# A change to a kernel

A Trainium2 kernel in Tile for eight cores. Each change is traced through the code before it is run; then its result is given, and at the end why.

## The inputs

From the reference program:

~~~python
kernel_name = 'mk_adaln_d2_jaxref_r8_f3b044'
~~~

The reference program's inputs, by name, type and shape, before any split over the cores:

~~~text
L0_attn_x: bfloat16 [32, 256, 128]
L0_attn_W_qkv: bfloat16 [384, 128]
L0_attn_b_qkv: bfloat16 [384]
L0_attn_W_out: bfloat16 [128, 128]
L0_attn_b_out: bfloat16 [128]
L0_ffn_Wr: bfloat16 [128, 8]
L0_ffn_W1: bfloat16 [8, 128, 512]
L0_ffn_W2: bfloat16 [8, 512, 128]
L0_c: bfloat16 [32, 128]
L0_wmod: bfloat16 [128, 768]
L1_attn_ln_scale: bfloat16 [128]
L1_attn_ln_bias: bfloat16 [128]
L1_attn_wq: bfloat16 [128, 128]
L1_attn_wk: bfloat16 [128, 128]
L1_attn_wv: bfloat16 [128, 128]
L1_ffn_rms_w: bfloat16 [128]
L1_ffn_gate_w: bfloat16 [8, 128]
L1_ffn_W1: bfloat16 [8, 128, 512]
L1_ffn_b1: bfloat16 [8, 512]
L1_ffn_W2: bfloat16 [8, 512, 128]
L1_ffn_b2: bfloat16 [8, 128]
L1_c: bfloat16 [32, 128]
L1_wmod: bfloat16 [128, 768]
~~~

## The kernel

This version passes the check below. Parts that the changes do not touch are left out, as marked.

~~~python
import math
import numpy as np
import concourse.bass as bass
from concourse.kernels.custom_comms.operand import DstId, remote_transfer
from concourse.libnrt import TRN2_NUM_CORES_PER_NODE, PhysicalAddress, logical_to_physical_core_id
from concourse.replica_groups import get_dma_mask_from_physical
from concourse import bass_isa, mybir
F32 = mybir.dt.float32
F16 = mybir.dt.float16
BF16 = mybir.dt.bfloat16
U32 = mybir.dt.uint32
ALU = mybir.AluOpType
ACT = mybir.ActivationFunctionType
AX = mybir.AxisListType
NSEQ = 4
SHIFT = 60.0
SC0 = 8 ** -0.5
SC1 = 128 ** -0.5
CORES = ("core_a", "core_b", "hbm")
def input_shard_spec():
    return {
        "L0_attn_x": (CORES, None, None),
        "L0_c": (CORES, None),
        "L1_c": (CORES, None),
    }
def _consts():
    slope = 2.0 ** (-0.5 * np.arange(16))
    ch = np.float16(slope * math.sqrt(8.0)).astype(np.float32)
# ... lines 29 to 42 left out
def kernel(tc, ins, outs):
# ... lines 44 to 48 left out
    qk_d = nc.inline_tensor(np.stack([qc_np, kc_np], 1).astype(f16), name="c_qk")
    diag_np = np.zeros((128, 16, 128), f16)
    diag_np[np.arange(128), :, np.arange(128)] = -ch
    diag_d = nc.inline_tensor(diag_np, name="c_diag")
    rel_d = nc.inline_tensor(rel_np.astype(f16), name="c_rel")
    iota_d = nc.inline_tensor(np.tile(np.arange(8, dtype=np.float32), (128, 1)), name="c_iota")
    from contextlib import ExitStack
    with ExitStack() as es:
        cst = es.enter_context(tc.tile_pool(name="cst", bufs=1))
        sb = es.enter_context(tc.tile_pool(name="sb", bufs=2))
        big = es.enter_context(tc.tile_pool(name="big", bufs=2))
        dram = es.enter_context(tc.tile_pool(name="dram", bufs=1, space=bass.MemoryType.DRAM))
        ps_s = es.enter_context(tc.tile_pool(name="ps_s", bufs=2, space=bass.MemoryType.PSUM))
        ps_w = es.enter_context(tc.tile_pool(name="ps_w", bufs=1, space=bass.MemoryType.PSUM))
        ps_f = es.enter_context(tc.tile_pool(name="ps_f", bufs=3, space=bass.MemoryType.PSUM))
        ps_o = es.enter_context(tc.tile_pool(name="ps_o", bufs=1, space=bass.MemoryType.PSUM))
        ps_y = es.enter_context(tc.tile_pool(name="ps_y", bufs=1, space=bass.MemoryType.PSUM))
        def work(dtype=F32, shape=(128, 512), pool=None):
            pool = pool or ps_w
            return pool.tile(list(shape), dtype, tag="w", name="w")
        def run(stages):
            live = [[b, i, g, n, b, e, 0] for i, (g, n, b, e) in enumerate(stages)]
            while live:
                one = min(live, key=lambda v: v[:2])
                _, _, g, n, b, e, k = one
                if next(g, "end") == "end":
                    live.remove(one)
                    continue
                one[6] = k + 1
                one[0] = min(b + (e - b) * (k + 1) / n, e - 1e-3)
        crow = cst.tile([8, 128], F32, name="crow")
        c_bf = cst.tile([8, 128], BF16, name="c_bf")
        nc.sync.dma_start(out=c_bf[0:4, :], in_=ins["L0_c"][:, :])
        nc.sync.dma_start(out=c_bf[4:8, :], in_=ins["L1_c"][:, :])
        eye32 = cst.tile([128, 128], F32, name="eye32")
        nc.scalar.dma_start(out=eye32[:], in_=eye_d[:, :])
        xbf = cst.tile([128, NSEQ, 2, 128], BF16, name="xbf")
        nc.sync.dma_start(out=xbf[:, 0], in_=ins["L0_attn_x"][0].rearrange("(j p) d -> p j d", p=128))
        wmod = cst.tile([128, 2, 768], BF16, name="wmod")
        nc.scalar.dma_start(out=wmod[:, 0], in_=ins["L0_wmod"][:, :])
        wq_raw = cst.tile([128, 4, 128], BF16, name="wq_raw")
        nc.sync.dma_start(out=wq_raw[:, 0:3], in_=ins["L0_attn_W_qkv"][:, :].rearrange("(c p) d -> p c d", p=128))
        bq_bc = cst.tile([128, 384], BF16, name="bq_bc")
        nc.scalar.dma_start(out=bq_bc[:], in_=ins["L0_attn_b_qkv"][:].partition_broadcast(128))
        nc.sync.dma_start(out=wq_raw[:, 3], in_=ins["L0_attn_W_out"][:, :])
        qkaug = [cst.tile([128, 2, 2, 512], F16, name=f"qkaug_{i}") for i in range(3)]
        nc.scalar.dma_start(out=qkaug[0][:], in_=qk_d[:, :, :, :])
        rel2 = cst.tile([128, 2, 128], F16, name="rel2")
        nc.sync.dma_start(out=rel2[:, 0], in_=rel_d[:, :])
        nc.sync.dma_start(out=rel2[:, 1], in_=rel_d[:, :])
        nc.sync.dma_start(out=xbf[:, 1:NSEQ], in_=ins["L0_attn_x"][1:NSEQ].rearrange("s (j p) d -> p (s j) d", p=128))
        diag = cst.tile([128, 16, 128], F16, name="diag")
        nc.scalar.dma_start(out=diag[:], in_=diag_d[:, :, :])
        bo_bc = cst.tile([128, 128], BF16, name="bo_bc")
        wr = cst.tile([128, 8], BF16, name="wr")
        iota8 = cst.tile([128, 8], F32, name="iota8")
        wff = [cst.tile([128, 8192], BF16, name=f"wff_{l}") for l in range(2)]
        w1 = [w[:, 0:4096].rearrange("p (e f) -> p e f", e=8) for w in wff]
        w2 = [w[:, 4096:8192].rearrange("p (e c d) -> p e c d", e=8, c=4) for w in wff]
        every = wff[0][:].rearrange("p (r s f) -> p r s f", r=8, s=NSEQ)
        wqkv1 = cst.tile([128, 3, 128], BF16, name="wqkv1")
        lnw_bc = cst.tile([128, 2, 128], BF16, name="lnw_bc")
        rmsw_bc = cst.tile([128, 128], BF16, name="rmsw_bc")
        gw_raw = cst.tile([128, 128], BF16, name="gw_raw")
        b1p = cst.tile([128, 512], BF16, name="b1p")
        b2p = cst.tile([128, 128], BF16, name="b2p")
        def load_ffn(l):
            for e in range(0, 8, 2):
                nc.sync.dma_start(out=w1[l][:, e:e + 2], in_=ins[f"L{l}_ffn_W1"][e:e + 2].rearrange("e d f -> d e f"))
                for ee in (e, e + 1):
                    nc.sync.dma_start(out=w2[l][:, ee], in_=ins[f"L{l}_ffn_W2"][ee].rearrange("(c p) d -> p c d", p=128))
        def load0():
            nc.sync.dma_start(out=bo_bc[:], in_=ins["L0_attn_b_out"][:].partition_broadcast(128))
            nc.sync.dma_start(out=wr[:], in_=ins["L0_ffn_Wr"][:, :])
            nc.sync.dma_start(out=iota8[:], in_=iota_d[:, :])
            nc.sync.dma_start(out=wmod[:, 1], in_=ins["L1_wmod"][:, :])
            load_ffn(0)
        def load1():
            for i, n in enumerate(("wq", "wk", "wv")):
                nc.sync.dma_start(out=wqkv1[:, i], in_=ins[f"L1_attn_{n}"][:, :])
# ... lines 129 to 138 left out
        qbd = [cst.tile([128, 16, 256], F16, name=f"qbd_{i}") for i in range(3)]
        nc.vector.memset(qbd[0][:].bitcast(U32), 0)
        epsv = cst.tile([128, 4], F32, name="epsv")
# ... lines 142 to 144 left out
        kxs = [cst.tile([128, 1], F16, name=f"kxs_{i}") for i in range(3)]
        for i in range(3):
            nc.vector.memset(kxs[i][:], 0.0)
        sc32 = cst.tile([128, 128], F32, name="sc32")
        nc.vector.memset(sc32[:], 0.0)
        vaug = [cst.tile([128, 2, 16, 9], F16, name=f"vaug_{i}") for i in range(3)]
# ... lines 151 to 154 left out
        maskpad = [cst.tile([128, 2, 128], F16, name=f"maskpad_{i}") for i in range(2)]
        nc.scalar.preload_act_table_set("natural_log_exp_and_others")
        def late_setup():
            nc.gpsimd.tensor_copy(out=qkaug[2][:], in_=qkaug[0][:])
            yield
            nc.gpsimd.memset(qbd[2][:], 0.0)
            yield
            for i in range(2):
                nc.gpsimd.memset(maskpad[i][:], 0.0)
            yield
        nc.vector.tensor_copy(out=crow[:], in_=c_bf[:])
        ce = cst.tile([8, 128], F32, name="ce")
        nc.scalar.activation(out=ce[:], in_=crow[:], func=ACT.Exp, scale=-1.0)
        nc.vector.tensor_scalar(out=ce[:], in0=ce[:], scalar1=1.0, scalar2=None, op0=ALU.add)
        nc.vector.reciprocal(out=ce[:], in_=ce[:])
        nc.vector.tensor_tensor(out=sc32[0:8, :], in0=crow[:], in1=ce[:], op=ALU.mult)
        eye16 = cst.tile([128, 128], F16, name="eye16")
        nc.vector.tensor_copy(out=eye16[:], in_=eye32[:])
        eyeb = cst.tile([128, 128], BF16, name="eyeb")
        nc.vector.tensor_copy(out=eyeb[:], in_=eye32[:])
        pt = work()
        nc.tensor.transpose(out=pt[:, 0:128], in_=sc32[:], identity=eye32[:])
        scT = cst.tile([128, 2, 8], F16, name="scT")
        scT32 = cst.tile([128, 8], F32, name="scT32")
        nc.vector.tensor_copy(out=scT32[:], in_=pt[:, 0:8])
        nc.vector.tensor_copy(out=scT[:, 0], in_=scT32[:])
        nc.vector.tensor_tensor(out=scT[:, 1], in0=scT32[:], in1=scT[:, 0], op=ALU.subtract)
        modT = cst.tile([128, 6, 4], F32, name="modT")
        gbc0 = cst.tile([128, NSEQ, 2, 128], F32, name="gbc0")
        mb1 = cst.tile([128, NSEQ, 6, 128], F32, name="mb1")
        pm = work(shape=(128, 6, 4))
        for j in range(6):
            for hl in range(2):
                nc.tensor.matmul(out=pm[:, j], lhsT=wmod[:, 0, 128 * j:128 * j + 128], rhs=scT[:, hl, 0:4], start=(hl == 0), stop=(hl == 1))
        nc.vector.tensor_copy(out=modT[:], in_=pm[:])
        for j in (1, 4):
            nc.vector.tensor_scalar(out=modT[:, j], in0=modT[:, j], scalar1=1.0, scalar2=None, op0=ALU.add)
        def mod_rows(l):
            mrow = sb.tile([4, 6, 128], F32, name="mrow", bufs=1)
            for hf in range(2):
                p = work(F32, (128, 384))
                for hl in range(2):
                    nc.tensor.matmul(out=p[:4], lhsT=scT[:, hl, 4 * l:4 * l + 4], rhs=wmod[:, l, 384 * hf:384 * hf + 384], start=(hl == 0), stop=(hl == 1))
                nc.vector.tensor_copy(out=mrow[:, 3 * hf:3 * hf + 3], in_=p[:4].rearrange("p (j d) -> p j d", j=3))
                yield
            gv = mrow[:, 2:6:3]
            sg = sb.tile([4, 2, 128], F32, name="sg", bufs=1)
            nc.vector.tensor_scalar(out=sg[:], in0=gv, scalar1=0.0, scalar2=0.5, op0=ALU.is_ge, op1=ALU.subtract)
            av = sb.tile([4, 2, 128], F32, name="av", bufs=1)
            nc.scalar.activation(out=av[:], in_=gv, func=ACT.Abs, scale=2.0)
            nc.vector.scalar_tensor_tensor(out=gv, in0=av[:], scalar=0.5, in1=sg[:], op0=ALU.max, op1=ALU.mult)
            yield
            dr = dram.tile([4, 768], F32, name=f"dr_{l}")
            if l == 1:
                nc.vector.tensor_scalar(out=mrow[:, 1:6:3], in0=mrow[:, 1:6:3], scalar1=1.0, scalar2=None, op0=ALU.add)
            nc.sync.dma_start(out=dr[:, :], in_=mrow[:].rearrange("p j d -> p (j d)"))
            yield
            if l == 0:
                for a in range(2):
                    nc.sync.dma_start(out=gbc0[:, :, a], in_=dr[:, 256 + 384 * a:384 + 384 * a].partition_broadcast(128))
            else:
                for s in range(NSEQ):
                    nc.sync.dma_start(out=mb1[:, s].rearrange("p j d -> p (j d)"), in_=dr[s, :].partition_broadcast(128))
            yield
        wT = cst.tile([128, 4, 128], BF16, name="wT")
        pw = work(BF16, (128, 4, 128))
        for i in range(4):
            nc.tensor.transpose(out=pw[:, i], in_=wq_raw[:, i], identity=eyeb[:])
        nc.vector.tensor_copy(out=wT[:], in_=pw[:])
        gwT = cst.tile([128, 8], BF16, name="gwT")
        xs = cst.tile([128, NSEQ, 2, 128], F32, name="xs")
        rinv_all = cst.tile([128, 2, NSEQ, 2, 16], F32, name="rinv_all")
        out_sb = cst.tile([128, NSEQ, 2, 128], BF16, name="out_sb")
        kTs = [cst.tile([128, 4, 256], F16, name=f"kT_{i}") for i in range(3)]
        xrs = [cst.tile([128, 2, 128], F32, name=f"xr_{i}") for i in range(3)]
        wos = [cst.tile([128, 128], F16, name=f"wo_{i}") for i in range(3)]
        ov = out[:, :, :].rearrange("(r s) (j p) d -> p r s j d", r=8, p=128)
        def send(cc, seqs):
            node = TRN2_NUM_CORES_PER_NODE
            phys = [[logical_to_physical_core_id(lg, nd, trn_type="TRN2") for lg in range(node)] for nd in range(4)]
            same = all(p == phys[0] for p in phys)
            for arm in tc.SwitchCoreId([mybir.EngineType.Pool], n=node if same else 4 * node):
# ... lines 237 to 240 left out
                if r == 0:
                    cc.wait_entry_barrier(synchronizes=[every])
                for s in seqs:
                    if r:
                        mask = get_dma_mask_from_physical(arm.pa.phys, dst)
                        cc.remote_dma_fused([remote_transfer(dst_ids=[DstId(rid=to.rid, pnc=to.pnc)], dma_engine_mask=mask, remote_sem=cc.sems[s].sem, src=out_sb[:, s].rearrange("p j d -> p (j d)"), dst=every[:, r, s])])
                    else:
                        n = sum(get_dma_mask_from_physical(phys[nd][lg + o], dst).bit_count() for o in range(1, 8))
                        cc.wait_inc(cc.sems[s], n, acquire=[every[:, :, s]])
        def store(seqs):
            for s in seqs:
                nc.sync.dma_start(out=ov[:, 0, s], in_=out_sb[:, s])
                for j in range(2):
                    nc.sync.dma_start(out=ov[:, 1:8, s, j], in_=every[:, 1:8, s, 128 * j:128 * j + 128])
        def norm(x, eps_col, dtype, name, t):
            st = sb.tile([128, 2, 6], F32, name=t + "st")
            mv = sb.tile([128, 2, 2], F32, name=t + "mv")
            for j in range(2):
                nc.vector.bn_stats(out=st[:, j], in_=x[:, j])
            for j in range(2):
                nc.vector.bn_aggr(out=mv[:, j], in_=st[:, j])
            rs = sb.tile([128, 2], F32, name=t + "rs")
            nc.scalar.activation(out=rs[:], in_=mv[:, :, 1], func=ACT.Ln, bias=epsv[:, eps_col:eps_col + 1], scale=1.0)
            nc.scalar.activation(out=rs[:], in_=rs[:], func=ACT.Exp, scale=-0.5)
            z = sb.tile([128, 2, 128], dtype, name=t + name, bufs=1 if t == "a" else 2)
            for j in range(2):
                nc.vector.tensor_scalar(out=z[:, j], in0=x[:, j], scalar1=mv[:, j, 0:1], scalar2=rs[:, j:j + 1], op0=ALU.subtract, op1=ALU.mult)
            return z
        def transp(z, dtype, pool):
            p = work(dtype, (128, 2, 128), pool)
            for j in range(2):
                nc.tensor.transpose(out=p[:, j], in_=z[:, j], identity=(eye32 if dtype == F32 else eye16)[:])
            return p
        def bc2(ap):
            return ap.unsqueeze(1).broadcast_to([128, 2, 128])
        def put_q(l, s):
            i = (4 * l + s) % 3
            aug = qkaug[i]
            pq = work(F16, (128, 4, 256))
            for g in range(4):
                for j in range(2):
                    nc.tensor.transpose(out=pq[:, g, 128 * j:128 * j + 128], in_=aug[:, 0, j, 128 * g:128 * g + 128], identity=eye16[:])
            qv = qbd[i][:].rearrange("p (g r) t -> p g r t", r=4)
            if l == 0 and s < 2:
                for r in range(4):
                    nc.vector.tensor_copy(out=qv[32 * r:32 * r + 32, :, r], in_=pq[32 * r:32 * r + 32])
            else:
                qT = sb.tile([128, 4, 256], F16, name="qT", bufs=1)
                nc.vector.tensor_copy(out=qT[:], in_=pq[:])
                for r in range(4):
                    nc.sync.dma_start(out=qv[32 * r:32 * r + 32, :, r], in_=qT[32 * r:32 * r + 32])
        def prep(l, s):
            x = xbf[:, s] if l == 0 else xs[:, s]
            i = (4 * l + s) % 3
            if l == 0:
                z = norm(x, 0, F16, "z16", "a")
                yield
                p = transp(z, F16, ps_w)
                hT = sb.tile([128, 256], F16, name="hT")
                nc.vector.tensor_scalar(out=hT[:].rearrange("p (j t) -> p j t", j=2), in0=p[:], scalar1=modT[:, 1, s:s + 1], scalar2=modT[:, 0, s:s + 1], op0=ALU.mult, op1=ALU.add)
                yield
                wqkv, bias = wT[:, 0:3].rearrange("p a d -> p (a d)"), bq_bc
            else:
                z = norm(x, 0, F32, "z32", "a")
                yield
                h = sb.tile([128, 2, 128], F32, name="ah", bufs=1)
# ... lines 307 to 311 left out
                xn = sb.tile([128, 2, 128], F32, name="axn", bufs=1)
                nc.gpsimd.tensor_tensor(out=xn[:], in0=z2[:], in1=bc2(lnw_bc[:, 0]), op=ALU.mult)
                xn16 = sb.tile([128, 2, 128], F16, name="xn16")
                nc.gpsimd.tensor_tensor(out=xn16[:], in0=xn[:], in1=bc2(lnw_bc[:, 1]), op=ALU.add)
                yield
                p = transp(xn16, F16, ps_w)
                hT = sb.tile([128, 256], F16, name="hT")
                nc.vector.tensor_copy(out=hT[:].rearrange("p (j t) -> p j t", j=2), in_=p[:])
                yield
                wqkv, bias = wqkv1[:].rearrange("p a d -> p (a d)"), None
            aug = qkaug[i]
            va = vaug[i]
            if l == 1 and s < 3:
                nc.gpsimd.memset(aug[:, 1].rearrange("p j (h c) -> p (j h) c", c=32)[:, :, 9:13], 0.0)
            for j in range(2):
                p = work(F32, (128, 384))
                nc.tensor.matmul(out=p[:], lhsT=hT[:, 128 * j:128 * j + 128], rhs=wqkv, start=True, stop=True)
                for a in range(3):
                    src = p[:, 128 * a:128 * a + 128].rearrange("p (h c) -> p h c", c=8)
                    if a < 2:
                        dst = aug[:, a, j].rearrange("p (h c) -> p h c", c=32)[:, :, 0:8]
                    else:
                        dst = va[:, j, :, 0:8]
# ... lines 335 to 339 left out
            sq = sb.tile([128, 2, 2, 16, 8], F32, name="sq", bufs=1)
            first = l == 0 and s == 0
            for a in (1, 0):
                for j in range(2):
                    v = aug[:, a, j].rearrange("p (h c) -> p h c", c=32)[:, :, 0:8]
                    (nc.vector if first and a == 1 else nc.gpsimd).tensor_tensor(out=sq[:, a, j], in0=v, in1=v, op=ALU.mult)
                yield
            n2 = sb.tile([128, 2, 2, 16], F32, name="n2")
            for a in (1, 0):
                nc.vector.tensor_reduce(out=n2[:, a], in_=sq[:, a], axis=AX.X, op=ALU.add)
            km = sb.tile([128, 16], F32, name="km")
            nc.vector.tensor_tensor(out=km[:], in0=n2[:, 1, 0], in1=n2[:, 1, 1], op=ALU.max)
            yield
            pm = work(F32, (128, 2, 128))
            nc.tensor.transpose(out=pm[:16, 0], in_=km[:], identity=eye32[:])
            kx = kxs[i]
            nc.vector.tensor_reduce(out=kx[:16], in_=pm[:16, 0], axis=AX.X, op=ALU.max)
            yield
            nc.tensor.matmul(out=pm[:, 1, 0:16], lhsT=kx[:].broadcast_to([128, 128]), rhs=eye16[:, 0:16], start=True, stop=True)
            kmx = pm[:, 1, 0:16]
            mm = sb.tile([128, 2, 16], F32, name="mm")
            nc.vector.tensor_tensor(out=mm[:], in0=n2[:, 0], in1=kmx.unsqueeze(1).broadcast_to([128, 2, 16]), op=ALU.mult)
            nc.vector.tensor_scalar(out=mm[:], in0=mm[:], scalar1=1e-12, scalar2=None, op0=ALU.max)
            yield
            nc.scalar.activation(out=mm[:], in_=mm[:], func=ACT.Ln)
            nc.scalar.activation(out=mm[:], in_=mm[:], func=ACT.Exp, scale=0.5)
            scl = SC0 if l == 0 else SC1
            nc.vector.tensor_scalar(out=aug[:, 0].rearrange("p j (h c) -> p j h c", c=32)[:, :, :, 8], in0=mm[:], scalar1=-1.0, scalar2=SHIFT / scl, op0=ALU.mult, op1=ALU.add)
            yield
            pk = work(F16, (128, 4, 256))
            for g in range(4):
                for j in range(2):
                    nc.tensor.transpose(out=pk[:, g, 128 * j:128 * j + 128], in_=aug[:, 1, j, 128 * g:128 * g + 128], identity=eye16[:])
            nc.vector.tensor_copy(out=kTs[i][:], in_=pk[:])
            yield
            put_q(l, s)
            yield
            if l == 0:
                nc.gpsimd.tensor_tensor(out=wos[i][:], in0=wT[:, 3], in1=gbc0[:, s, 0], op=ALU.mult)
                bo = sb.tile([128, 128], F32, name="bo")
                nc.gpsimd.tensor_tensor(out=bo[:], in0=bo_bc[:], in1=gbc0[:, s, 0], op=ALU.mult)
                nc.gpsimd.tensor_tensor(out=xrs[i][:], in0=x, in1=bc2(bo[:]), op=ALU.add)
            else:
                nc.gpsimd.tensor_tensor(out=xrs[i][:], in0=xn16[:], in1=bc2(mb1[:, s, 2]), op=ALU.mult)
                nc.gpsimd.tensor_tensor(out=xrs[i][:], in0=xrs[i][:], in1=x, op=ALU.add)
            yield
        def core(l, s):
            x = xs[:, s]
            i = (4 * l + s) % 3
            kT, qb, va = kTs[i], qbd[i], vaug[i]
            scl = SC0 if l == 0 else SC1
            po = ps_o.tile([128, 2, 16, 9], F32, name="po")
            for h in range(16):
                g = h // 4
                S = ps_s.tile([128, 2, 256], F32, name="S")
                nb = l == 0
                for kb in range(2):
                    nc.tensor.matmul(out=S[:, kb], lhsT=kT[:, g, 128 * kb:128 * kb + 128], rhs=qb[:, h], start=(kb == 0), stop=(kb == 1 and not nb), skip_group_check=True)
                if nb:
                    nc.tensor.matmul(out=S[:].rearrange("p a b -> p (a b)").rearrange("p (n f) -> p n f", f=128)[:, 0:4:3, :], lhsT=diag[:, h], rhs=rel2[:], start=False, stop=True, skip_group_check=True)
                P = big.tile([128, 2, 256], BF16, name="P", bufs=4)
                nc.scalar.activation(out=P[:], in_=S[:], func=ACT.Exp, scale=scl)
                for qi in range(2):
                    for kb in range(2):
                        nc.tensor.matmul(out=po[:, qi, h], lhsT=P[:, kb, 128 * qi:128 * qi + 128], rhs=va[:, kb, h], start=(kb == 0), stop=(kb == 1), skip_group_check=True)
                yield
            rv = rinv_all[:, l, s]
            nc.vector.reciprocal(out=rv, in_=po[:, :, :, 8])
            o = sb.tile([128, 2, 128], F16, name="o")
            for j in range(2):
                nc.vector.tensor_tensor(out=o[:, j].rearrange("p (h c) -> p h c", c=8), in0=po[:, j, :, 0:8], in1=rv[:, j].unsqueeze(2).broadcast_to([128, 16, 8]), op=ALU.mult)
            yield
            if l == 0:
                p = transp(o, F16, ps_w)
                oT = sb.tile([128, 2, 128], F16, name="oT")
                nc.vector.tensor_copy(out=oT[:], in_=p[:])
                yield
                p = work(F32, (128, 2, 128))
                for j in range(2):
                    nc.tensor.matmul(out=p[:, j], lhsT=oT[:, j], rhs=wos[i][:], start=True, stop=True)
                nc.vector.tensor_tensor(out=x, in0=p[:], in1=xrs[i][:], op=ALU.add)
            else:
                t = sb.tile([128, 2, 128], F32, name="at", bufs=1)
                nc.gpsimd.tensor_tensor(out=t[:], in0=o[:], in1=bc2(mb1[:, s, 2]), op=ALU.mult)
                nc.gpsimd.tensor_tensor(out=x, in0=xrs[i][:], in1=t[:], op=ALU.add)
            yield
        def router(h32, h16, w, lg):
            hlo = sb.tile([128, 256], F16, name="hlo")
            nc.gpsimd.tensor_tensor(out=hlo[:], in0=h32[:].rearrange("p j t -> p (j t)"), in1=h16[:], op=ALU.subtract)
            pl = work(F32, (128, 2, 8), ps_f)
            for j in range(2):
                nc.tensor.matmul(out=pl[:, j], lhsT=h16[:, 128 * j:128 * j + 128], rhs=w[:], start=True, stop=False)
                nc.tensor.matmul(out=pl[:, j], lhsT=hlo[:, 128 * j:128 * j + 128], rhs=w[:], start=False, stop=True)
            nc.vector.tensor_copy(out=lg[:], in_=pl[:])
        def diagonals(gate):
            dg = big.tile([128, 2, 8, 128], F16, name="dg")
            for e in range(8):
                for j in range(2):
                    nc.gpsimd.tensor_scalar(out=dg[:, j, e], in0=eye16[:], scalar1=gate[:, j, e:e + 1], scalar2=1.0, op0=ALU.mult, op1=ALU.mult)
            return dg
        def ffn0(s):
# ... lines 441 to 444 left out
            h32 = sb.tile([128, 2, 128], F32, name="h32")
            nc.vector.tensor_scalar(out=h32[:], in0=p[:], scalar1=modT[:, 4, s:s + 1], scalar2=modT[:, 3, s:s + 1], op0=ALU.mult, op1=ALU.add)
            yield
            h16 = sb.tile([128, 256], F16, name="h16")
            nc.scalar.copy(out=h16[:], in_=h32[:].rearrange("p j t -> p (j t)"))
            yield
            def route():
                lg = sb.tile([128, 2, 8], F32, name="lg")
                router(h32, h16, wr, lg)
                yield
                mx = sb.tile([128, 2, 8], F32, name="mx")
                ix = sb.tile([128, 2, 8], U32, name="ix")
# ... lines 457 to 460 left out
                ixf = sb.tile([128, 2, 2], F32, name="ixf")
                nc.vector.tensor_copy(out=ixf[:], in_=ix[:, :, 0:2])
                ww = sb.tile([128, 2, 2], F32, name="ww")
                dd = sb.tile([128, 2], F32, name="dd")
                nc.vector.tensor_tensor(out=dd[:], in0=mx[:, :, 1], in1=mx[:, :, 0], op=ALU.subtract)
                nc.scalar.activation(out=dd[:], in_=dd[:], func=ACT.Exp)
                sm = sb.tile([128, 2], F32, name="sm")
# ... lines 468 to 471 left out
                g1 = sb.tile([128, 2, 8], F32, name="g1")
                g2 = sb.tile([128, 2, 8], F32, name="g2")
                gate = sb.tile([128, 2, 8], F32, name="gate")
# ... lines 475 to 482 left out
            y = ps_y.tile([128, 2, 128], F32, name="y")
            ysb = []
            def combine(ep, first, last):
                for e in range(2):
                    for j in range(2):
                        nc.tensor.matmul(out=y[:, j], lhsT=dg[:, j, 2 * ep + e], rhs=ysb[ep][:, j, e], start=(first and e == 0 and j == 0), stop=last, skip_group_check=True)
            done = 0
            for ep in range(4):
                Y = work(F32, (128, 2, 2, 128), ps_f)
                for e1 in range(2):
                    e = 2 * ep + e1
                    for c2 in range(2):
                        zt = work(F32, (128, 2, 256), ps_f)
                        for cc in range(2):
                            c = c2 * 2 + cc
                            nc.tensor.matmul(out=zt[:, cc], lhsT=w1[0][:, e, 128 * c:128 * c + 128], rhs=h16[:], start=True, stop=True, skip_group_check=True)
                        hid = big.tile([128, 2, 256], F16, name="hid", bufs=4)
                        if c2 == 0:
                            nc.scalar.activation(out=hid[:], in_=zt[:], func=ACT.Relu)
                        else:
                            nc.vector.tensor_scalar(out=hid[:], in0=zt[:], scalar1=0.0, scalar2=None, op0=ALU.max)
                        for cc in range(2):
                            c = c2 * 2 + cc
                            for j in range(2):
                                nc.tensor.matmul(out=Y[:, j, e1], lhsT=hid[:, cc, 128 * j:128 * j + 128], rhs=w2[0][:, e, c], start=(e1 == 0 and c == 0 and j == 0), stop=(c == 3), skip_group_check=True)
                        yield
                        if dg is None:
                            dg = next(rt)
                ys = big.tile([128, 2, 2, 128], F16, name="ysb", bufs=4)
                nc.scalar.copy(out=ys[:], in_=Y[:])
                ysb.append(ys)
                yield
                while dg is not None and done < ep:
                    combine(done, done == 0, False)
                    done += 1
                    yield
            while done < 4:
                combine(done, done == 0, done == 3)
                done += 1
            t = sb.tile([128, 2, 128], F32, name="ft")
            nc.vector.tensor_tensor(out=t[:], in0=y[:], in1=bc2(gbc0[:, s, 1]), op=ALU.mult)
            nc.gpsimd.tensor_tensor(out=x, in0=x, in1=t[:], op=ALU.add)
            yield
        def gate_bc(gate, e0, h16, hg, on_act):
            p = work(F32, (128, 2, 256), ps_f)
            for e in range(2):
                for j in range(2):
                    nc.tensor.matmul(out=p[:, e, 128 * j:128 * j + 128], lhsT=gate[:, j, e0 + e:e0 + e + 1].broadcast_to([128, 128]), rhs=eye16[:], start=True, stop=True, skip_group_check=True)
            hb = h16[:].unsqueeze(1).broadcast_to([128, 2, 256])
            if on_act:
                gs = big.tile([128, 2, 256], F16, name="gsb")
                nc.scalar.copy(out=gs[:], in_=p[:])
                nc.vector.tensor_tensor(out=hg[:, e0:e0 + 2], in0=gs[:], in1=hb, op=ALU.mult)
            else:
                nc.vector.tensor_tensor(out=hg[:, e0:e0 + 2], in0=p[:], in1=hb, op=ALU.mult)
        def ffn1(s):
# ... lines 539 to 541 left out
            h = sb.tile([128, 2, 128], F32, name="fh", bufs=1)
# ... lines 543 to 545 left out
            sqh = sb.tile([128, 2, 128], F32, name="sqh", bufs=1)
            ms = sb.tile([128, 2], F32, name="ms")
# ... lines 548 to 552 left out
            xn = sb.tile([128, 2, 128], F32, name="fxn", bufs=1)
# ... lines 554 to 556 left out
            h32 = sb.tile([128, 2, 128], F32, name="h32")
            nc.vector.tensor_copy(out=h32[:], in_=p[:])
            yield
            h16 = sb.tile([128, 256], F16, name="h16")
            nc.scalar.copy(out=h16[:], in_=h32[:].rearrange("p j t -> p (j t)"))
            lg = sb.tile([128, 2, 8], F32, name="lg")
            router(h32, h16, gwT, lg)
            yield
            mx = sb.tile([128, 2, 8], F32, name="mx")
            ix = sb.tile([128, 2, 8], U32, name="ix")
# ... lines 567 to 569 left out
            ixf = sb.tile([128, 2], F32, name="ixf1")
# ... lines 571 to 578 left out
            mT = sb.tile([128, 256], F16, name="mT")
            nc.vector.tensor_copy(out=mT[:].rearrange("p (j t) -> p j t", j=2), in_=p[:])
            yield
            hg = big.tile([128, 8, 256], F16, name="hg", bufs=1)
# ... lines 583 to 585 left out
            mf = sb.tile([128, 2, 8], F32, name="mf")
            nc.vector.tensor_copy(out=mf[:], in_=mp[:, :, 0:8])
            dg = diagonals(mf)
            ex = sb.tile([128, 2, 8], F32, name="ex")
            nc.vector.tensor_tensor(out=ex[:], in0=lg[:], in1=mx[:, :, 0:1].broadcast_to([128, 2, 8]), op=ALU.subtract)
            nc.scalar.activation(out=ex[:], in_=ex[:], func=ACT.Exp)
            sco = sb.tile([128, 2], F32, name="sco")
# ... lines 593 to 595 left out
            hid = big.tile([128, 4, 256], F16, name="hid1", bufs=1)
            for c2 in range(2):
# ... lines 598 to 604 left out
                zc = big.tile([128, 2, 256], F16, name="zc")
                nc.vector.tensor_scalar(out=zc[:], in0=zt[:], scalar1=-40.0, scalar2=None, op0=ALU.max)
                ez = big.tile([128, 2, 256], F32, name="ez", bufs=1)
                nc.scalar.activation(out=ez[:], in_=zc[:], func=ACT.Exp, scale=-1.0)
                nc.scalar.activation(out=ez[:], in_=ez[:], func=ACT.Ln, bias=epsv[:, 2:3], scale=1.0)
                sg = big.tile([128, 2, 256], F16, name="sgm")
# ... lines 611 to 613 left out
            y = ps_y.tile([128, 2, 128], F32, name="y")
            for j in range(2):
                nc.tensor.matmul(out=y[:, j], lhsT=mT[:, 128 * j:128 * j + 128], rhs=b2p[:], start=(j == 0), stop=False, skip_group_check=True)
            for eh in range(2):
                for j in range(2):
                    Y = work(F32, (128, 4, 128), ps_f)
                    for c in range(4):
                        nc.tensor.matmul(out=Y[:], lhsT=hid[:, c, 128 * j:128 * j + 128], rhs=w2[1][:, 4 * eh:4 * eh + 4, c], start=(c == 0), stop=(c == 3))
                    ys = big.tile([128, 4, 128], F16, name="ysb", bufs=4)
                    nc.scalar.copy(out=ys[:], in_=Y[:])
                    yield
                    for e in range(4):
                        nc.tensor.matmul(out=y[:, j], lhsT=dg[:, j, 4 * eh + e], rhs=ys[:, e], start=False, stop=(eh == 1 and e == 3), skip_group_check=True)
                    yield
            t = sb.tile([128, 2, 128], F32, name="ft")
# ... lines 629 to 631 left out
            yield
        def setup1():
            p = work(BF16, (128, 128))
            nc.tensor.transpose(out=p[:], in_=gw_raw[:], identity=eyeb[:])
            nc.vector.tensor_copy(out=gwT[:], in_=p[:, 0:8])
            yield
        def loads():
            load0()
            yield
            load1()
            yield
        units = [(l, s) for l in range(2) for s in range(NSEQ)]
        def ffn(u):
            l, s = units[u]
            return ffn1(s) if l else ffn0(s)
        stages = [(mod_rows(0), 4, -2.4, -1.6), (loads(), 2, -1.5, -1.0), (late_setup(), 7, -1.4, 1.0), (mod_rows(1), 4, -1.0, 0.5), (setup1(), 1, 1.4, 1.5)]
        begin = [-2.5, -1.3, 0.2, 1.2, 2.55, 3.55, 4.55, 5.55]
        end = [-0.3, -0.1, 1.9, 2.9, 3.95, 4.95, 5.95, 6.95]
        for u in range(8):
            stages.append((prep(*units[u]), 14, begin[u], end[u]))
            stages.append((core(*units[u]), 18, u, u + 1))
            if u < 7:
                stages.append((ffn(u), 26, u + 1, u + 2.5 if u < 6 else 8))
        run(stages)
        cc = es.enter_context(tc.collective(replica_groups=[list(range(8))], shared_outs=[every], sems=NSEQ))
# ... lines 657 to 662 left out
~~~

## The check

Each version is built for the chip and then run in the instruction-level simulator with its race detector on. The run must end, and the outputs must be finite and agree with the reference within bounds. A version can fail by a data race, a semaphore race, a deadlock, NaN or inf, wrong values, a read of memory that it has not written, or a refusal by the build. The simulator fills memory that was never written with NaN and refuses most reads of bytes that still belong to an earlier tile. Tile gives a tile its slot at its first write; tiles of one tag take their slots in the order in which the code first writes them, while other ready work may be reordered; a deadlock over slots is found when the kernel is built. The race detector takes semaphore waits and drains, with what follows from them, as order. Queue order serves between TensorE's matmuls and transposes, except in the row-tile case below; on another engine it does not order a compute instruction's write after an earlier compute instruction's read, whatever the distance. It also counts as data races, when nothing orders them, two engines on one PSUM bank and 32-partition quadrant, reads included; two matmuls from different row tiles of one tiling mode into one bank and quadrant; and two Pool instructions in which different Q7 cores both read or both write the same 16 partitions, the cores being counted from each operand's start partition. A wait on an engine's compute instruction covers its earlier compute instructions. Most reads of SBUF or PSUM bytes last written under another tensor's name are refused, padding included.

## Change 1, to the kernel above

~~~diff
--- before.py
+++ after.py
@@ -60,8 +60,9 @@
         dram = es.enter_context(tc.tile_pool(name="dram", bufs=1, space=bass.MemoryType.DRAM))
         ps_s = es.enter_context(tc.tile_pool(name="ps_s", bufs=2, space=bass.MemoryType.PSUM))
         ps_w = es.enter_context(tc.tile_pool(name="ps_w", bufs=1, space=bass.MemoryType.PSUM))
-        ps_f = es.enter_context(tc.tile_pool(name="ps_f", bufs=3, space=bass.MemoryType.PSUM))
+        ps_f = es.enter_context(tc.tile_pool(name="ps_f", bufs=2, space=bass.MemoryType.PSUM))
         ps_o = es.enter_context(tc.tile_pool(name="ps_o", bufs=1, space=bass.MemoryType.PSUM))
+        ps_Y = es.enter_context(tc.tile_pool(name="ps_Y", bufs=1, space=bass.MemoryType.PSUM))
         ps_y = es.enter_context(tc.tile_pool(name="ps_y", bufs=1, space=bass.MemoryType.PSUM))
         def work(dtype=F32, shape=(128, 512), pool=None):
             pool = pool or ps_w
@@ -78,27 +79,26 @@
                 one[0] = min(b + (e - b) * (k + 1) / n, e - 1e-3)
         crow = cst.tile([8, 128], F32, name="crow")
         c_bf = cst.tile([8, 128], BF16, name="c_bf")
+        eye32 = cst.tile([128, 128], F32, name="eye32")
+        xbf = cst.tile([128, NSEQ, 2, 128], BF16, name="xbf")
+        wmod = cst.tile([128, 2, 768], BF16, name="wmod")
+        wq_raw = cst.tile([128, 4, 128], BF16, name="wq_raw")
+        bq_bc = cst.tile([128, 384], BF16, name="bq_bc")
+        qkaug = [cst.tile([128, 2, 2, 512], F16, name=f"qkaug_{i}") for i in range(3)]
+        rel2 = cst.tile([128, 2, 128], F16, name="rel2")
+        diag = cst.tile([128, 16, 128], F16, name="diag")
         nc.sync.dma_start(out=c_bf[0:4, :], in_=ins["L0_c"][:, :])
-        nc.sync.dma_start(out=c_bf[4:8, :], in_=ins["L1_c"][:, :])
-        eye32 = cst.tile([128, 128], F32, name="eye32")
+        nc.scalar.dma_start(out=c_bf[4:8, :], in_=ins["L1_c"][:, :])
+        nc.sync.dma_start(out=xbf[:], in_=ins["L0_attn_x"][:].rearrange("s (j p) d -> p (s j) d", p=128))
         nc.scalar.dma_start(out=eye32[:], in_=eye_d[:, :])
-        xbf = cst.tile([128, NSEQ, 2, 128], BF16, name="xbf")
-        nc.sync.dma_start(out=xbf[:, 0], in_=ins["L0_attn_x"][0].rearrange("(j p) d -> p j d", p=128))
-        wmod = cst.tile([128, 2, 768], BF16, name="wmod")
+        nc.sync.dma_start(out=wq_raw[:, 0:3], in_=ins["L0_attn_W_qkv"][:, :].rearrange("(c p) d -> p c d", p=128))
         nc.scalar.dma_start(out=wmod[:, 0], in_=ins["L0_wmod"][:, :])
-        wq_raw = cst.tile([128, 4, 128], BF16, name="wq_raw")
-        nc.sync.dma_start(out=wq_raw[:, 0:3], in_=ins["L0_attn_W_qkv"][:, :].rearrange("(c p) d -> p c d", p=128))
-        bq_bc = cst.tile([128, 384], BF16, name="bq_bc")
-        nc.scalar.dma_start(out=bq_bc[:], in_=ins["L0_attn_b_qkv"][:].partition_broadcast(128))
+        nc.sync.dma_start(out=qkaug[0][:], in_=qk_d[:, :, :, :])
+        nc.sync.dma_start(out=bq_bc[:], in_=ins["L0_attn_b_qkv"][:].partition_broadcast(128))
+        for a in range(2):
+            nc.sync.dma_start(out=rel2[:, a], in_=rel_d[:, :])
+        nc.sync.dma_start(out=diag[:], in_=diag_d[:, :, :])
         nc.sync.dma_start(out=wq_raw[:, 3], in_=ins["L0_attn_W_out"][:, :])
-        qkaug = [cst.tile([128, 2, 2, 512], F16, name=f"qkaug_{i}") for i in range(3)]
-        nc.scalar.dma_start(out=qkaug[0][:], in_=qk_d[:, :, :, :])
-        rel2 = cst.tile([128, 2, 128], F16, name="rel2")
-        nc.sync.dma_start(out=rel2[:, 0], in_=rel_d[:, :])
-        nc.sync.dma_start(out=rel2[:, 1], in_=rel_d[:, :])
-        nc.sync.dma_start(out=xbf[:, 1:NSEQ], in_=ins["L0_attn_x"][1:NSEQ].rearrange("s (j p) d -> p (s j) d", p=128))
-        diag = cst.tile([128, 16, 128], F16, name="diag")
-        nc.scalar.dma_start(out=diag[:], in_=diag_d[:, :, :])
         bo_bc = cst.tile([128, 128], BF16, name="bo_bc")
         wr = cst.tile([128, 8], BF16, name="wr")
         iota8 = cst.tile([128, 8], F32, name="iota8")
@@ -172,7 +172,7 @@
         nc.vector.tensor_copy(out=eye16[:], in_=eye32[:])
         eyeb = cst.tile([128, 128], BF16, name="eyeb")
         nc.vector.tensor_copy(out=eyeb[:], in_=eye32[:])
-        pt = work()
+        pt = work(pool=ps_f)
         nc.tensor.transpose(out=pt[:, 0:128], in_=sc32[:], identity=eye32[:])
         scT = cst.tile([128, 2, 8], F16, name="scT")
         scT32 = cst.tile([128, 8], F32, name="scT32")
@@ -182,7 +182,7 @@
         modT = cst.tile([128, 6, 4], F32, name="modT")
         gbc0 = cst.tile([128, NSEQ, 2, 128], F32, name="gbc0")
         mb1 = cst.tile([128, NSEQ, 6, 128], F32, name="mb1")
-        pm = work(shape=(128, 6, 4))
+        pm = work(shape=(128, 6, 4), pool=ps_f)
         for j in range(6):
             for hl in range(2):
                 nc.tensor.matmul(out=pm[:, j], lhsT=wmod[:, 0, 128 * j:128 * j + 128], rhs=scT[:, hl, 0:4], start=(hl == 0), stop=(hl == 1))
@@ -192,7 +192,7 @@
         def mod_rows(l):
             mrow = sb.tile([4, 6, 128], F32, name="mrow", bufs=1)
             for hf in range(2):
-                p = work(F32, (128, 384))
+                p = work(F32, (128, 384), ps_Y)
                 for hl in range(2):
                     nc.tensor.matmul(out=p[:4], lhsT=scT[:, hl, 4 * l:4 * l + 4], rhs=wmod[:, l, 384 * hf:384 * hf + 384], start=(hl == 0), stop=(hl == 1))
                 nc.vector.tensor_copy(out=mrow[:, 3 * hf:3 * hf + 3], in_=p[:4].rearrange("p (j d) -> p j d", j=3))
@@ -217,7 +217,7 @@
                     nc.sync.dma_start(out=mb1[:, s].rearrange("p j d -> p (j d)"), in_=dr[s, :].partition_broadcast(128))
             yield
         wT = cst.tile([128, 4, 128], BF16, name="wT")
-        pw = work(BF16, (128, 4, 128))
+        pw = work(BF16, (128, 4, 128), ps_w)
         for i in range(4):
             nc.tensor.transpose(out=pw[:, i], in_=wq_raw[:, i], identity=eyeb[:])
         nc.vector.tensor_copy(out=wT[:], in_=pw[:])
@@ -273,29 +273,30 @@
             return p
         def bc2(ap):
             return ap.unsqueeze(1).broadcast_to([128, 2, 128])
-        def put_q(l, s):
+        def put_q(l, s, pool):
             i = (4 * l + s) % 3
             aug = qkaug[i]
-            pq = work(F16, (128, 4, 256))
+            pq = work(F16, (128, 4, 256), pool)
             for g in range(4):
                 for j in range(2):
                     nc.tensor.transpose(out=pq[:, g, 128 * j:128 * j + 128], in_=aug[:, 0, j, 128 * g:128 * g + 128], identity=eye16[:])
             qv = qbd[i][:].rearrange("p (g r) t -> p g r t", r=4)
             if l == 0 and s < 2:
                 for r in range(4):
-                    nc.vector.tensor_copy(out=qv[32 * r:32 * r + 32, :, r], in_=pq[32 * r:32 * r + 32])
+                    (nc.vector.tensor_copy if r % 2 == 0 else nc.scalar.copy)(out=qv[32 * r:32 * r + 32, :, r], in_=pq[32 * r:32 * r + 32])
             else:
                 qT = sb.tile([128, 4, 256], F16, name="qT", bufs=1)
                 nc.vector.tensor_copy(out=qT[:], in_=pq[:])
                 for r in range(4):
                     nc.sync.dma_start(out=qv[32 * r:32 * r + 32, :, r], in_=qT[32 * r:32 * r + 32])
         def prep(l, s):
+            pool = ps_f if l == 0 and s == 1 else ps_w
             x = xbf[:, s] if l == 0 else xs[:, s]
             i = (4 * l + s) % 3
             if l == 0:
                 z = norm(x, 0, F16, "z16", "a")
                 yield
-                p = transp(z, F16, ps_w)
+                p = transp(z, F16, pool)
                 hT = sb.tile([128, 256], F16, name="hT")
                 nc.vector.tensor_scalar(out=hT[:].rearrange("p (j t) -> p j t", j=2), in0=p[:], scalar1=modT[:, 1, s:s + 1], scalar2=modT[:, 0, s:s + 1], op0=ALU.mult, op1=ALU.add)
                 yield
@@ -314,7 +315,7 @@
                 xn16 = sb.tile([128, 2, 128], F16, name="xn16")
                 nc.gpsimd.tensor_tensor(out=xn16[:], in0=xn[:], in1=bc2(lnw_bc[:, 1]), op=ALU.add)
                 yield
-                p = transp(xn16, F16, ps_w)
+                p = transp(xn16, F16, pool)
                 hT = sb.tile([128, 256], F16, name="hT")
                 nc.vector.tensor_copy(out=hT[:].rearrange("p (j t) -> p j t", j=2), in_=p[:])
                 yield
@@ -324,7 +325,7 @@
             if l == 1 and s < 3:
                 nc.gpsimd.memset(aug[:, 1].rearrange("p j (h c) -> p (j h) c", c=32)[:, :, 9:13], 0.0)
             for j in range(2):
-                p = work(F32, (128, 384))
+                p = work(F32, (128, 384), pool)
                 nc.tensor.matmul(out=p[:], lhsT=hT[:, 128 * j:128 * j + 128], rhs=wqkv, start=True, stop=True)
                 for a in range(3):
                     src = p[:, 128 * a:128 * a + 128].rearrange("p (h c) -> p h c", c=8)
@@ -344,13 +345,19 @@
                     v = aug[:, a, j].rearrange("p (h c) -> p h c", c=32)[:, :, 0:8]
                     (nc.vector if first and a == 1 else nc.gpsimd).tensor_tensor(out=sq[:, a, j], in0=v, in1=v, op=ALU.mult)
                 yield
+            pk = work(F16, (128, 4, 256), pool)
+            for g in range(4):
+                for j in range(2):
+                    nc.tensor.transpose(out=pk[:, g, 128 * j:128 * j + 128], in_=aug[:, 1, j, 128 * g:128 * g + 128], identity=eye16[:])
+            (nc.scalar.copy if first else nc.vector.tensor_copy)(out=kTs[i][:], in_=pk[:])
+            yield
             n2 = sb.tile([128, 2, 2, 16], F32, name="n2")
             for a in (1, 0):
                 nc.vector.tensor_reduce(out=n2[:, a], in_=sq[:, a], axis=AX.X, op=ALU.add)
             km = sb.tile([128, 16], F32, name="km")
             nc.vector.tensor_tensor(out=km[:], in0=n2[:, 1, 0], in1=n2[:, 1, 1], op=ALU.max)
             yield
-            pm = work(F32, (128, 2, 128))
+            pm = work(F32, (128, 2, 128), pool)
             nc.tensor.transpose(out=pm[:16, 0], in_=km[:], identity=eye32[:])
             kx = kxs[i]
             nc.vector.tensor_reduce(out=kx[:16], in_=pm[:16, 0], axis=AX.X, op=ALU.max)
@@ -366,13 +373,7 @@
             scl = SC0 if l == 0 else SC1
             nc.vector.tensor_scalar(out=aug[:, 0].rearrange("p j (h c) -> p j h c", c=32)[:, :, :, 8], in0=mm[:], scalar1=-1.0, scalar2=SHIFT / scl, op0=ALU.mult, op1=ALU.add)
             yield
-            pk = work(F16, (128, 4, 256))
-            for g in range(4):
-                for j in range(2):
-                    nc.tensor.transpose(out=pk[:, g, 128 * j:128 * j + 128], in_=aug[:, 1, j, 128 * g:128 * g + 128], identity=eye16[:])
-            nc.vector.tensor_copy(out=kTs[i][:], in_=pk[:])
-            yield
-            put_q(l, s)
+            put_q(l, s, pool)
             yield
             if l == 0:
                 nc.gpsimd.tensor_tensor(out=wos[i][:], in0=wT[:, 3], in1=gbc0[:, s, 0], op=ALU.mult)
@@ -389,7 +390,7 @@
             kT, qb, va = kTs[i], qbd[i], vaug[i]
             scl = SC0 if l == 0 else SC1
             po = ps_o.tile([128, 2, 16, 9], F32, name="po")
-            for h in range(16):
+            def scores(h):
                 g = h // 4
                 S = ps_s.tile([128, 2, 256], F32, name="S")
                 nb = l == 0
@@ -399,9 +400,15 @@
                     nc.tensor.matmul(out=S[:].rearrange("p a b -> p (a b)").rearrange("p (n f) -> p n f", f=128)[:, 0:4:3, :], lhsT=diag[:, h], rhs=rel2[:], start=False, stop=True, skip_group_check=True)
                 P = big.tile([128, 2, 256], BF16, name="P", bufs=4)
                 nc.scalar.activation(out=P[:], in_=S[:], func=ACT.Exp, scale=scl)
+                return P
+            P = scores(0)
+            yield
+            for h in range(16):
+                nxt = scores(h + 1) if h < 15 else None
                 for qi in range(2):
                     for kb in range(2):
                         nc.tensor.matmul(out=po[:, qi, h], lhsT=P[:, kb, 128 * qi:128 * qi + 128], rhs=va[:, kb, h], start=(kb == 0), stop=(kb == 1), skip_group_check=True)
+                P = nxt
                 yield
             rv = rinv_all[:, l, s]
             nc.vector.reciprocal(out=rv, in_=po[:, :, :, 8])
@@ -487,35 +494,44 @@
                     for j in range(2):
                         nc.tensor.matmul(out=y[:, j], lhsT=dg[:, j, 2 * ep + e], rhs=ysb[ep][:, j, e], start=(first and e == 0 and j == 0), stop=last, skip_group_check=True)
             done = 0
-            for ep in range(4):
-                Y = work(F32, (128, 2, 2, 128), ps_f)
-                for e1 in range(2):
-                    e = 2 * ep + e1
-                    for c2 in range(2):
-                        zt = work(F32, (128, 2, 256), ps_f)
-                        for cc in range(2):
-                            c = c2 * 2 + cc
-                            nc.tensor.matmul(out=zt[:, cc], lhsT=w1[0][:, e, 128 * c:128 * c + 128], rhs=h16[:], start=True, stop=True, skip_group_check=True)
-                        hid = big.tile([128, 2, 256], F16, name="hid", bufs=4)
-                        if c2 == 0:
-                            nc.scalar.activation(out=hid[:], in_=zt[:], func=ACT.Relu)
-                        else:
-                            nc.vector.tensor_scalar(out=hid[:], in0=zt[:], scalar1=0.0, scalar2=None, op0=ALU.max)
-                        for cc in range(2):
-                            c = c2 * 2 + cc
-                            for j in range(2):
-                                nc.tensor.matmul(out=Y[:, j, e1], lhsT=hid[:, cc, 128 * j:128 * j + 128], rhs=w2[0][:, e, c], start=(e1 == 0 and c == 0 and j == 0), stop=(c == 3), skip_group_check=True)
+            Ys = []
+            def up(k):
+                e, c2 = k // 2, k % 2
+                zt = work(F32, (128, 2, 256), ps_f)
+                for cc in range(2):
+                    c = c2 * 2 + cc
+                    nc.tensor.matmul(out=zt[:, cc], lhsT=w1[0][:, e, 128 * c:128 * c + 128], rhs=h16[:], start=True, stop=True, skip_group_check=True)
+                hid = big.tile([128, 2, 256], F16, name="hid", bufs=4)
+                if c2 == 0:
+                    nc.scalar.activation(out=hid[:], in_=zt[:], func=ACT.Relu)
+                else:
+                    nc.vector.tensor_scalar(out=hid[:], in0=zt[:], scalar1=0.0, scalar2=None, op0=ALU.max)
+                return hid
+            hid = up(0)
+            yield
+            for k in range(16):
+                nxt = up(k + 1) if k < 15 else None
+                e, c2 = k // 2, k % 2
+                ep, e1 = e // 2, e % 2
+                if k % 4 == 0:
+                    Y = work(F32, (128, 2, 2, 128), ps_Y)
+                for cc in range(2):
+                    c = c2 * 2 + cc
+                    for j in range(2):
+                        nc.tensor.matmul(out=Y[:, j, e1], lhsT=hid[:, cc, 128 * j:128 * j + 128], rhs=w2[0][:, e, c], start=(e1 == 0 and c == 0 and j == 0), stop=(c == 3), skip_group_check=True)
+                hid = nxt
+                yield
+                if dg is None:
+                    dg = next(rt)
+                if k % 4 == 3:
+                    ys = big.tile([128, 2, 2, 128], F16, name="ysb", bufs=4)
+                    nc.scalar.copy(out=ys[:], in_=Y[:])
+                    ysb.append(ys)
+                    yield
+                    while dg is not None and done < ep:
+                        combine(done, done == 0, False)
+                        done += 1
                         yield
-                        if dg is None:
-                            dg = next(rt)
-                ys = big.tile([128, 2, 2, 128], F16, name="ysb", bufs=4)
-                nc.scalar.copy(out=ys[:], in_=Y[:])
-                ysb.append(ys)
-                yield
-                while dg is not None and done < ep:
-                    combine(done, done == 0, False)
-                    done += 1
-                    yield
             while done < 4:
                 combine(done, done == 0, done == 3)
                 done += 1
@@ -616,7 +632,7 @@
                 nc.tensor.matmul(out=y[:, j], lhsT=mT[:, 128 * j:128 * j + 128], rhs=b2p[:], start=(j == 0), stop=False, skip_group_check=True)
             for eh in range(2):
                 for j in range(2):
-                    Y = work(F32, (128, 4, 128), ps_f)
+                    Y = work(F32, (128, 4, 128), ps_Y if j == 0 else ps_f)
                     for c in range(4):
                         nc.tensor.matmul(out=Y[:], lhsT=hid[:, c, 128 * j:128 * j + 128], rhs=w2[1][:, 4 * eh:4 * eh + 4, c], start=(c == 0), stop=(c == 3))
                     ys = big.tile([128, 4, 128], F16, name="ysb", bufs=4)
@@ -644,9 +660,9 @@
         def ffn(u):
             l, s = units[u]
             return ffn1(s) if l else ffn0(s)
-        stages = [(mod_rows(0), 4, -2.4, -1.6), (loads(), 2, -1.5, -1.0), (late_setup(), 7, -1.4, 1.0), (mod_rows(1), 4, -1.0, 0.5), (setup1(), 1, 1.4, 1.5)]
+        stages = [(loads(), 2, -1.6, -1.5), (mod_rows(0), 4, -0.9, -0.4), (late_setup(), 6, -1.0, 0.5), (mod_rows(1), 4, 0.0, 0.8), (setup1(), 1, 1.4, 1.5)]
         begin = [-2.5, -1.3, 0.2, 1.2, 2.55, 3.55, 4.55, 5.55]
-        end = [-0.3, -0.1, 1.9, 2.9, 3.95, 4.95, 5.95, 6.95]
+        end = [-1.0, -0.1, 0.9, 1.9, 3.1, 4.1, 5.1, 6.1]
         for u in range(8):
             stages.append((prep(*units[u]), 14, begin[u], end[u]))
             stages.append((core(*units[u]), 18, u, u + 1))
~~~

### Trace

1. Hunks in order.
 - Pools: `ps_f` goes from 3 to 2 buffers, and a new `ps_Y` has one.
 - Initial loads: `cst.tile` calls are hoisted, `xbf` becomes one DMA, and several DMAs change queue.
 - `pt` and `pm` move to `ps_f`, `mod_rows` uses `ps_Y`, and `pw` names `ps_w`.
 - `put_q` takes a pool. Two of its four copies go to ScalarE.
 - `prep` takes `ps_f` for unit (0,1). The `pk` block moves ahead of `n2`.
 - `core` is software-pipelined by one head through `scores`.
 - `ffn0` is pipelined through `up`, with `Y` in `ps_Y`. `ffn1` alternates `ps_Y` and `ps_f`.
 - The start and end points in `stages` and `end` change.

2. PSUM space. Before: `ps_s` 2, `ps_w` 1, `ps_f` 3, `ps_o` 1, `ps_y` 1, which is 8 banks. After: 2+1+2+1+1+1 = 8. The largest tiles, such as `S` at 2*256*4 = 2048 bytes or `pk` at 4*256*2 = 2048 bytes, each fill exactly one bank. The total fits.

3. Initial loads. `xbf[:]` is [128,4,2,128] against `p (s j) d`, the same flattening that the old `xbf[:, 1:NSEQ]` load used, so element order is s, j, d. `c_bf[4:8]` merely moves to the scalar queue. Every tile is still written by a DMA before `run`, `wq_raw[:, 3]` included, ahead of its reader `pw`. No byte lost its writer here.

4. ScalarE copies in `put_q`. They read F16 PSUM at partitions 32 and 96 and write F16 SBUF. The Trainium skill's PSUM page allows ScalarE reads of any dtype at element alignment. Do VectorE and ScalarE meet in one bank and quadrant? r picks one quadrant each, so these four reads stay apart. Legal.

5. `pk` moved. It reads `aug[:, 1]`, whose columns were written in the `for j` loop (lines 335 to 339 are left out), and nothing in the moved-over text writes `aug[:, 1]`. The removed position was followed by `put_q`, which reads `aug[:, 0]`; that still follows the write of column 8. Sound.

6. `core` pipelining. Trip h=0: `scores(0)`, yield, `scores(1)`, then `po` for head 0 with P0. Middle h=7: `scores(8)`, PV with P7. Last h=15: `nxt` is None, PV with P15. At most two P live against bufs=4, and two S against bufs=2. Values line up.

7. `ffn0` pipelining. k=0: e=0, c2=0, `up(1)` issued, Y allocated, `start` true at e1=0, c=0, j=0. k=3: e=1, c2=1, `ep`=0, the last c=3 and then the copy to `ys`. k=15: e=7, c2=1, `ep`=3. The group is still 16 matmuls per `ep` into one bank with one start. The numbers agree with the old nesting.

8. Can `ps_Y` with one slot deadlock when two `ffn0` units overlap? ffn(u) runs to u+2.5 and ffn(u+1) starts at u+2, at equal step length. A Y of the later unit may wait for the earlier Y. While it waits, at most three blocked `hid` of the later unit precede the earlier unit's last needed `hid` in a group; the fourth slot turns over through the earlier unit's own tiles. The earlier Y closes, so no cycle appears from the printed lines.

9. Now the order in which `run` emits code. Each generator sits at position `b + (e - b) * (k + 1) / n`, clamped to `e - 1e-3`, and the smallest position goes next. Old values: `mod_rows(0)` from -2.4 to -1.6, `prep(0,0)` from -2.5 to -0.3. New values: `mod_rows(0)` from -0.9, `prep(0,0)` from -2.5 to -1.0.

10. `prep(0,0)` by hand: step (1.5)/14 = 0.107. First resume at -2.5, then -2.393; after 7 yields -1.75; after 12 yields about -1.214; at most -1.001 ever. Hence every segment of it, whatever the left-out lines add in yields, is emitted before position -0.9, where `mod_rows(0)` executes its first line.

11. What does the tail of `prep(0,0)` read? `nc.gpsimd.tensor_tensor(out=wos[i][:], in0=wT[:, 3], in1=gbc0[:, s, 0], op=ALU.mult)`, then `bo` from `bo_bc` and `gbc0[:, s, 0]`, then `xrs[0]`. `wT` was filled before `run`. `bo_bc` is loaded in `load0`, emitted at -1.6, while the tail runs after about -1.3. That one is in time.

12. Who writes `gbc0`? Its only printed writer is `nc.sync.dma_start(out=gbc0[:, :, a], in_=dr[...].partition_broadcast(128))` in `mod_rows(0)`, after three yields: with step 0.5/4 = 0.125, at -0.9+0.375 = -0.525. The tile is created just before `mod_rows`, after the left-out setup lines other than those of `load1` have run, so none of those can fill it, and those of `load1` likely do not; the left-out lines of `prep` lie in the projection part, and `ffn0` starts at 1.0. Could the framework defer the read? Dependencies follow the order in which the code traces accesses: a read traced first gives the later DMA a write-after-read edge, never the reverse. So `wos[0]` and `bo` are computed from `gbc0` bytes that nothing has written.

13. Other order changes. `prep(0,1)` runs from -1.3 to -0.1 with step about 0.086; its tail comes near -0.27, after the `gbc0` DMA at -0.525. `late_setup` finishes its three printed segments by -0.5, before `prep(0,2)` at 0.2. `mod_rows(1)` from 0.0 needs `wmod[:, 1]`, loaded at -1.6, and `mb1` is first read after 2.55. Only unit (0,0) is out of order.

14. Forecast. The fault in step 12 is certain on every schedule, because it is fixed by trace order: Pool reads never-written `gbc0` for sequence 0. NaN would follow through `wos[0]` and `xrs[0]` into `xs[:, 0]`, but the unwritten read comes first. Slot deadlock from step 8 is only a remote possibility. The expected first failure is a read of unwritten memory.

Verdict before the run: it reads memory that it has not written, or goes out of bounds (chance of passing: 3 in 100).

### Result

The version read memory that it had not written, or went out of bounds.

~~~text
concourse.bass_interp.WorkerFailure: Worker process crashed during simulation: 1 (exit code 1), 2 (exit code 1), 3 (exit code 1), 4 (exit code 1), 5 (exit code 1), 6 (exit code 1), 7 (exit code 1), 8 (exit code 1)
Worker 1 raised RuntimeError: Attempt to read data for sbuf tensor gbc0_203 (id: 48) accessed memory that's uninitialized
(The other workers' errors are in this exception's `raised`, and on stderr.)
~~~

## Trying a fix

Step 12 found this fault: the message's `gbc0_203` is the `gbc0` that the tail of `prep(0,0)` reads before `mod_rows(0)` fills it. The id 48 and worker 1 only name tile and process. The `stages` entry must again emit that DMA first.

~~~diff
--- before.py
+++ after.py
@@ -661,5 +661,5 @@
             l, s = units[u]
             return ffn1(s) if l else ffn0(s)
-        stages = [(loads(), 2, -1.6, -1.5), (mod_rows(0), 4, -0.9, -0.4), (late_setup(), 6, -1.0, 0.5), (mod_rows(1), 4, 0.0, 0.8), (setup1(), 1, 1.4, 1.5)]
+        stages = [(loads(), 2, -1.6, -1.5), (mod_rows(0), 4, -2.4, -1.6), (late_setup(), 6, -1.0, 0.5), (mod_rows(1), 4, 0.0, 0.8), (setup1(), 1, 1.4, 1.5)]
         begin = [-2.5, -1.3, 0.2, 1.2, 2.55, 3.55, 4.55, 5.55]
         end = [-1.0, -0.1, 0.9, 1.9, 3.1, 4.1, 5.1, 6.1]
~~~

Four yields precede the `gbc0` DMA, so it is emitted at -1.601. Ten printed yields precede the tail of `prep(0,0)`, which therefore starts no earlier than about -1.43; `load0` at -1.6 also precedes it. `prep(0,1)` reads later still. PSUM stays at 8 banks, and `mod_rows` holds `ps_Y` before any `ffn0`. The remaining risk is a hidden slot deadlock among the pipelined `Y`, `hid` and `zt` tiles. Chance of passing: 77 in 100.

The patched version passed the check.

The pass confirms that tracing the `gbc0` DMA before the tail of `prep(0,0)` cures the fault; the patched version was not run on a chip. The patch gives up one part of the change, the later place of `mod_rows(0)`, and keeps the rest. "must again emit" is too strong for the `stages` entry: the DMA has to be traced first, but tracing the reads of `gbc0` later is another place to mend. In the tail of `prep(0,0)` these are two, for `wos[0]` and for `bo`. A later `end[0]` alone may not do: with `mod_rows(0)` at the change's later place and only the printed yields counted, `prep(0,1)` also reads `gbc0` too early.

## Why change 1 failed

The deciding rule comes from the code and from dependency tracking over accesses in traced order: a DMA traced after a read can only be ordered after it. Before the change, the numbers in `stages` and `end` protected these lines: the DMA came at -1.601, while the tail followed at least ten printed yields, at -0.93 or later. A chip would be harmed too (not run): `wos[0]` and `bo` would be built from whatever bytes SBUF held.

The trace in hindsight. The forecast was right. Steps 10 to 12 decided it: `prep(0,0)` ends before `mod_rows(0)` begins.

Step 12 is false in "after three yields" and "-0.525": two yields in the `hf` loop, one after `gv` and one after the `dr` DMA make four, and the clamp gives -0.401. Step 13 is false in "after the `gbc0` DMA at -0.525" for the same reason. Its "-0.27" and "Only unit (0,0) is out of order" rest on left-out yields: ten printed yields put the tail of `prep(0,1)` at -0.443, before -0.401. Step 11's "after about -1.3" likewise guesses; ten printed yields give -1.43, still after `load0` at -1.6. Step 12 is also false in "the left-out lines of `prep` lie in the projection part": lines 307 to 311 lie in the branch for layer 1, which unit (0,0) does not run, so its conclusion stands.

Step 5 is false in saying that the columns of `aug[:, 1]` were written in the `for j` loop: that loop's `dst` covers only the first 8 of each 32, and `pk` reads all 32. For unit (0,0) the others come from the `qk_d` DMA, which comes before `run`, so the move is sound there.

Step 3 is false in "Every tile is still written by a DMA before `run`": `wmod[:, 1]` is loaded by `load0` inside `run`, and `qkaug[2]` is filled by Pool in `late_setup`; neither is the fault. The result settles that `gbc0` was unwritten; the pass of the patched version shows no slot deadlock there.

To carry over. When a change shifts the positions of staged generators, count the yields before each producer's write and each consumer's read and compare the resulting trace positions, including the clamp at the stage's end.
